# A change to a kernel

A Trainium2 kernel in raw Bass. Each change is traced through the code before it is run; then its result is given, and at the end why.

## The inputs

From the reference program:

~~~python
kernel_name = 'mk_prb_d1_jaxref_r8_3a9162'
~~~

The reference program's inputs, by name, type and shape:

~~~text
L0_attn_x: float32 [8, 512, 128]
L0_attn_norm_w: float32 [128]
L0_attn_in_proj_w: float32 [512, 128]
L0_attn_conv_w: float32 [256, 1, 4]
L0_attn_conv_b: float32 [256]
L0_attn_x_proj_w: float32 [40, 256]
L0_attn_dt_proj_w: float32 [256, 8]
L0_attn_dt_proj_b: float32 [256]
L0_attn_A_log: float32 [256, 16]
L0_attn_D_param: float32 [256]
L0_attn_out_proj_w: float32 [128, 256]
L0_ffn_w_router: float32 [8, 128]
L0_ffn_w_gate: float32 [8, 128, 352]
L0_ffn_w_up: float32 [8, 128, 352]
L0_ffn_w_down: float32 [8, 352, 128]
~~~

## The kernel

This version passes the check below. Parts that the changes do not touch are left out, as marked.

~~~python
import numpy as np
import concourse.bass as bass
from concourse import mybir
from contextlib import ExitStack
FP32 = mybir.dt.float32
FP16 = mybir.dt.float16
ALU = mybir.AluOpType
ACT = mybir.ActivationFunctionType
AX = mybir.AxisListType
def build(nc, x, norm_w, w_in, conv_w, conv_b, x_proj, dt_proj, dt_b, a_log, d_par, w_out,
          w_router, w_gu, w_dn, ident, rank8, before, tri, lanes, xn_rows, y_slots, b_rows, out):
    P = 128
    NB, T, H = 8, 512, 128
    TT = T // P
    NT = NB * TT
    NH = 2
    C = NH * P
    S = 16
    K = conv_w.shape[0]
    R = dt_proj.shape[0]
    E, F = w_gu.shape[0], w_gu.shape[2] // 2
    NF = 3
    FS = F // NF
    FW = F - (NF - 1) * FS
    FN = [FS] * (NF - 1) + [FW]
    NJ = 72
    assert NJ * P >= 2 * NT * P + E * (P - 1)
    CH = 4
    NXS = 5
# ... lines 30 to 36 stand in the diff
    NG8, NSLOT = 8, 3
    MAGIC = 12582912.0
    ctx = ExitStack()
    with ctx:
        def sb(name, shape, dt=FP32):
            return ctx.enter_context(nc.sbuf_tensor(name, shape, dt))
        def sem(name):
            return ctx.enter_context(nc.semaphore(name))
        id_sb = sb("id_sb", [P, P])
        rank_sb = sb("rank_sb", [P, E])
        nw_sb = sb("nw_sb", [P, 1])
        wk_sb = sb("wk_sb", [P, K, C])
        wz_sb = sb("wz_sb", [P, C])
        cb_sb = sb("cb_sb", [P, NH])
        xp_sb = sb("xp_sb", [P, NH, R + 2 * S])
        dtw_full = sb("dtw_sb", [2 * S + R, C])
        dtw_sb = dtw_full[2 * S:2 * S + R, :]
        dd_sb = sb("dd_sb", [P, NH, P])
        dtb_sb = sb("dtb_sb", [P, NH])
        a_sb = sb("a_sb", [P, NH, S])
        d_sb = sb("d_sb", [P, NH])
        wo_sb = sb("wo_sb", [P, NH, H])
        wr_sb = sb("wr_sb", [P, E])
        wgu_sb = [sb(f"wgu_sb{i}", [P, 2 * F]) for i in range(NW)]
        wd_sb = [sb(f"wd_sb{i}", [P, NF, H]) for i in range(NW)]
        x_sb = sb("x_sb", [P, NT, H])
# ... lines 63 to 124 left out
        b_ring = [xn_all[:, :, :].rearrange("p n h -> p (n h)")[:, i * CH * T:(i + 1) * CH * T].rearrange("p (s t) -> p s t", t=T)
                  for i in range(2)]
        c_ring = [xh_all[:, :, :].rearrange("p n h -> p (n h)")[:, i * CH * T:(i + 1) * CH * T].rearrange("p (s t) -> p s t", t=T)
# ... lines 128 to 146 left out
        DBU = bank[0:2]
        XD = bank[5]
        HT = [bank[2 + q][:, :].rearrange("p (a c) -> p a c", a=2) for q in range(2)]
        YB = bank[2:4]
        FB = bank[4:6]
        GB, UB = bank[6], bank[7]
        DAB2, DAB3 = (bank[0], bank[1]), (bank[0], bank[1], bank[5])
        XHB, LGB, MAP = bank[6], bank[7], bank[6]
        names = """in_taps in_first in_rest in_x0 in_x1 in_x2 in_x3 w_in0 w_in1 w_in2 w_in3 w_scaled ones rk_mm xs_in0 xs_in1
                   xs_in2 xs_in3 xs_in4 xt_mm xt_rdy th_rdy ga_rdy hid_rdy dn_mm ys_rdy ys_out0 ys_out1 gat0
                   gat1 gat2 gat3 gat4 gat5 gat6 gat7 gat8 gat9 gat10 gat11 gat12 gat13 gat14 gat15 yg_a yg_p yg_v comb_mm comb dbuT_a sp_corr a_ready stats_bn st rms_rt xn_w xn_out xh_w
                   xh_pe xhT_c lgmm oh_out rt top_rdy sel_rdy tot_mm tot_out rk_out slot_rdy texp_rdy lohi_rdy lo_rdy hi_set hi_rdy hi_p map_mm src_rdy
                   exp_rt x_pad acc_w g_mm u_mm bct_rdy dbu_p row_mm dbu_0 b_st b_in0 b_in1 c_in0 c_in1
                   br_mm dbu_rdy da_rdy h_rdy p_rdy acc_mm y_out y0 dd_rdy ht_rdy y_acc xc_mm x_th x_half u_rdy v_mm
                   v_out bc_mm bc_rdy z_mm z_rdy sp_exp sp_ln sp_rem sp_w sp_sum z_th delta_rdy du_rdy
                   dut_mm dut_rdy yb_mm g_rdy o_mm o_rdy o_out""".split()
        s = {k: sem(k) for k in names}
        def wait(eng, name, val):
            if val > 0:
                eng.wait_ge(s[name], val)
        SLOTS = [(1, k) for k in range(2, S)] + [(b, k) for b in (2, 3, 4) for k in range(S)] + [(5, k) for k in range(10)]
        assert len(SLOTS) == NJ
        TILE = {b * S + k: j for j, (b, k) in enumerate(SLOTS)}
        def tile(g):
            return TILE.get(g)
        ORDER = (0, 4, 5, 1, 6, 2, 7, 3)
        HOT_STEP = {9: (0, 1), 10: (2,), 11: (3,), 12: (4, 5), 13: (6,), 14: (7,)}
        MAP_STEP = {10: (0, 1), 11: (2,), 12: (3,), 13: (4, 5), 14: (6,), 15: (7,)}
        def slot_of(g):
# ... lines 176 to 182 stand in the diff
            return sum(m < n for m in BY_PE)
        def pooled_before(n):
            return sum(m < n for m in BY_POOL)
# ... lines 186 to 194 stand in the diff
                for n0 in ns:
                    AT_ACT.setdefault(b0 * S + k0 + 2, []).append(n0)
                    if b0 == NB - 1:
                        AT_POOL.setdefault(b0 * S + k0 + 1, []).append(n0)
# ... lines 199 to 206 stand in the diff
            if b < 6:
                return 2 * S * (b - 1) + m - 1
            if m >= 3:
                return 2 * S * (b - 1) + m - 2
            return 2 * S * (b - 2) + (2 * S - 1, 2 * S, 2 * S - 2 if b == 7 else 0)[m]
        def turned(b):
            return b in (0, NB - 2, NB - 1)
        block = ctx.enter_context(nc.Block())
        x_v = x.rearrange("(n p) h -> p n h", p=P)
        out_v = out.rearrange("(n p) h -> p n h", p=P)
        FIRST, REST = 16 * 5, 16 * 10
        XP = ((0, 4), (4, 12), (12, 22), (22, 32))
        @block.sync
        def _(sp):
            for i, (n0, n1) in enumerate(XP):
                if i == 1:
                    sp.wait_ge(s["in_first"], FIRST)
                sp.dma_start(x_sb[:, n0:n1, :], x_v[:, n0:n1, :]).then_inc(s[f"in_x{i}"], 16)
            for dst, src_of in ((dtw_sb, dt_proj), (wr_sb[:, :], w_router), (xp_sb[:, :, :], x_proj),
                                (a_sb[:, :, :], a_log), (rank_sb[:, :], rank8), (before_sb[:, :], before), (tri_sb[:, :, :], tri),
                                (lanes_sb[:, :], lanes), (d_sb[:, :], d_par), (wo_sb[:, :, :], w_out)):
                sp.dma_start(dst, src_of).then_inc(s["in_rest"], 16)
            for b in range(NB):
                sp.wait_ge(s["xn_w"], b * TT + TT)
                sp.dma_start(xn_rows[bass.ds(b * T, T), :].rearrange("(n p) h -> p n h", p=P),
                             xn_all[:, b * TT:(b + 1) * TT, :]).then_inc(s["xn_out"], 16)
# ... lines 233 to 246 left out
            def rows_in(b, c):
                if c == 0:
                    sp.wait_ge(s["b_st"], 16 * b)
                m = (b - 1) * (S // CH) + c
                wait(sp, "dbu_p", 2 * pooled_before(S + CH * (m - 1)))
                sp.dma_start(b_ring[c % 2], b_rows[bass.ds(b * 2 * S + c * CH, CH), :].rearrange("(a s) t -> a (s t)", a=1).to_broadcast([P, CH * T])).then_inc(s[f"b_in{c % 2}"], 16)
            def out_rows_in(b, c, first=False):
                if first:
                    sp.wait_ge(s["xh_pe"], NB)
                else:
                    wait(sp, "p_rdy", 2 * S * (b - 1) + 2 * CH * (c - 1))
                sp.dma_start(c_ring[c % 2], b_rows[bass.ds(b * 2 * S + S + c * CH, CH), :].rearrange("(a s) t -> a (s t)", a=1).to_broadcast([P, CH * T])).then_inc(s[f"c_in{c % 2}"], 16)
# ... lines 259 to 299 left out
        def raise_sum(eng, ops, b, hf):
            eng.wait_ge(s["sp_exp"], 2 * b + hf + 1)
            ops.tensor_tensor(sp_m[:, hf, :], sp_m[:, hf, :], sp_y[:, hf, :], ALU.add).then_inc(s["sp_sum"], 1)
        def correct(eng, ops, b, hf):
            eng.wait_ge(s["sp_corr"], b + 1)
            eng.wait_ge(s["sp_sum"], 2 * b + hf + 1)
            ops.tensor_tensor(sp_m[:, hf, :], sp_m[:, hf, :], sp_e[:, hf, :], ALU.subtract).then_inc(s["sp_rem"], 1)
        def remainder(eng, ops, b, halves=(0, 1)):
            for hf in halves:
                raise_sum(eng, ops, b, hf)
            for hf in halves:
                correct(eng, ops, b, hf)
        def softplus(eng, ops, b, q, halves=(0, 1)):
            eng.wait_ge(s["sp_ln"], b + 1)
            wait(eng, "da_rdy", 2 * S * (b - 1))
            for hf in halves:
                eng.wait_ge(s["sp_rem"], 2 * b + hf + 1)
                ops.tensor_tensor(delta[q][:, hf, :], sp_d[:, hf, :], sp_m[:, hf, :], ALU.add).then_inc(s["delta_rdy"], 1)
        def input_scale(eng, ops, b, q, halves=(0, 1)):
            if b == 2:
                eng.wait_ge(s["dut_mm"], 2)
            for hf in halves:
                eng.wait_ge(s["delta_rdy"], 2 * b + hf + 1)
                ops.tensor_tensor(du[q][:, hf, :], delta[q][:, hf, :], u_sb[b % 3][:, hf, :], ALU.mult).then_inc(s["du_rdy"], 1)
        @block.scalar
        def _(act):
# ... lines 326 to 334 left out
            def routing(k):
                if k == 5:
                    act.wait_ge(s["tot_mm"], 1)
                    nc.scalar.activation(totc[:, :], LGB[:, 0:2], ACT.Copy).then_inc(s["tot_out"], 1)
                if k == 6:
                    act.wait_ge(s["top_rdy"], 1)
                    nc.scalar.activation(p2[:, :], kk[:, :], ACT.Exp).then_inc(s["exp_rt"], 1)
                    act.wait_ge(s["rk_mm"], 1)
                    nc.scalar.activation(wgu_sb[2][:, 0:NT * E + E], LGB[:, 0:NT * E + E], ACT.Copy).then_inc(s["rk_out"], 1)
            root(ST_LN, slice(0, TT))
            root(ST_RMS, slice(0, TT))
            xh_out(0)
            def decay(n):
                b, k = n // S, n % S
                i = IN_SBUF.index(n)
                for hf in range(NH):
                    if i >= ND:
                        act.wait_ge(s["h_rdy"], 2 * IN_SBUF[i - ND] + hf + 1)
                    if k == 0:
                        act.wait_ge(s["delta_rdy"], 2 * b + hf + 1)
                    nc.scalar.activation(da_of(n)[:, hf, :], delta[b % 2][:, hf, :], ACT.Exp,
                                         scale=a_sb[:, hf, k:k + 1]).then_inc(s["da_rdy"], 1)
            def decay_bank(n, hf):
                b, k = n // S, n % S
                m = 2 * k + hf
                if b == 1 and k == 0:
                    act.wait_ge(s["h_rdy"], 2 * S - 1 + hf)
                else:
                    wait(act, "p_rdy", freed(b, m))
                if k == 0:
                    act.wait_ge(s["delta_rdy"], 2 * b + hf + 1)
                nc.scalar.activation(bank_of(b, m)[:, :], delta[b % 2][:, hf, :], ACT.Exp,
                                     scale=a_sb[:, hf, k:k + 1]).then_inc(s["da_rdy"], 1)
            def scaled(n):
                b, k = n // S, n % S
                q = b % 2
                if n == 1:
                    act.wait_ge(s["dut_rdy"], 2)
                elif n - 2 in BY_PE:
                    act.wait_ge(s["dbu_rdy"], 2 * turned_before(n - 1))
                else:
                    act.wait_ge(s["h_rdy"], 2 * (n - 1))
                    if b:
                        act.wait_ge(s["dut_rdy"], 2 * (b - 4))
                for t in range(TT):
                    last = nc.scalar.activation(dbuT[k % 2][:, t, :], duT[:, t, :], ACT.Copy,
                                                scale=bc_sb[q][:, t, k:k + 1])
                last.then_inc(s["dbuT_a"], 1)
            def input_turned(i):
                for c in range(2):
                    act.wait_ge(s["dut_mm"], 2 * i + c + 1)
                    nc.scalar.activation(duT[:, 2 * c:2 * c + 2, :], FB[1 - c][:, :].rearrange("p (a c) -> p a c", a=2),
                                         ACT.Copy).then_inc(s["dut_rdy"], 1)
            def step0(k):
                if k + 2 < S:
                    decay(k + 2)
                elif k + 1 == S:
                    decay_bank(S, 0)
                if 0 < k < S - 1:
                    scaled(k + 1)
                if k in z_step(0):
                    z_gate(0, k)
                if k < 4:
                    xh_out(k + 4)
                routing(k)
                if k in (1, 3):
                    silu(1, k // 2)
                if k == 5:
                    rows(1)
                if k in (6, 7):
                    magnitudes(1, k - 6)
                    vanishing(1, k - 6)
                if k == 7:
                    rounded(1)
                    corrected(1)
                if k == 11:
                    logarithm(1)
                if k in (11, 14):
                    half_tanh(2, k // 14)
            def step(b, k):
                g = b * S + k
                prev, here, nxt, nn = tile(g - 1), tile(g), tile(g + 1), tile(g + 2)
                more = b < NB - 1
                if b < 6:
                    decay_bank(g, 1)
# ... lines 420 to 435 stand in the diff
                        decay(g + 2)
                    if k == 0:
                        input_turned(2)
                    elif k + 1 < S:
                        scaled(g + 1)
                if prev is not None:
                    out_out(prev)
                if more:
                    early(b, k)
                if k in z_step(b):
                    z_gate(b, k)
                if b < 6:
                    decay_bank(g + 1, 0)
                elif b == 6 and k + 1 < S and g + 1 not in BY_PE:
                    decay_bank(g + 1, 1)
                elif b == 6 and k + 1 == S:
                    decay_bank(g + 1, 0)
                    decay_bank(g + 1, 1)
                if nxt is not None:
# ... lines 455 to 460 stand in the diff
                if more:
                    late(b, k)
# ... lines 463 to 473 stand in the diff
            def weighted(n):
                act.wait_ge(s[f"gat{n % NG}"], 32 * (n // NG + 1))
                at = yg[n // TT % 4]
# ... lines 477 to 492 stand in the diff
                nc.scalar.activation(zs_sb[:, hf, :], FB[0][:, :], ACT.Tanh, scale=0.5).then_inc(s["z_th"], 1)
            def y_evac(b):
                act.wait_ge(s["y0"], TT)
                last = b * S if b < NB - 1 else (NB - 2) * S + TURNED + 1
                for i in range(2):
                    wait(act, "acc_mm", 2 * last - 1 + i)
                    at = y_sb if b < NB - 1 else y_end
                    nc.scalar.activation(at[:, 2 * i:2 * i + 2, :], HT[i], ACT.Copy).then_inc(s["y_out"], 1)
            def slots_out(j):
                act.wait_ge(s["xt_mm"], j + 1)
                wait(act, "u_mm", j - 1)
                nc.scalar.activation(xT[j % 2][:, :], XD[:, 0:P], ACT.Copy).then_inc(s["xt_rdy"], 1)
            def gate_out(j):
                act.wait_ge(s["g_mm"], j + 1)
                wait(act, "ga_rdy", j)
                nc.scalar.activation(th[:, :], GB[0:FW, 0:NF * P], ACT.Tanh, scale=0.5).then_inc(s["th_rdy"], 1)
            def out_out(j):
                wait(act, "dn_mm", j + 1)
                wait(act, f"ys_out{j % 2}", 16 * (j // 2))
                nc.scalar.activation(ys[j % 2][:, :], XD[:, P:P + H], ACT.Copy).then_inc(s["ys_rdy"], 1)
            def silu(c, hf):
                act.wait_ge(s["xc_mm"], 2 * c + hf + 1)
                nc.scalar.activation(u_sb[c % 3][:, hf, :], FB[0 if c else hf][:, :], ACT.Silu,
                                     bias=cb_sb[:, hf:hf + 1]).then_inc(s["u_rdy"], 1)
            def half_tanh(c, hf):
                act.wait_ge(s["xc_mm"], 2 * c + hf + 1)
                wait(act, "du_rdy", 2 * (c - 2))
                at = u_sb[c % 3][:, hf, :]
                nc.scalar.activation(at, FB[1 if c == 2 else 0][:, :], ACT.Tanh, scale=0.5,
                                     bias=cbh_sb[:, hf:hf + 1]).then_inc(s["x_th"], 1)
                act.wait_ge(s["x_th"], 2 * (c - 2) + hf + 1)
                nc.scalar.activation(at, at, ACT.Identity, scale=0.5, bias=sign_sb[:, 2:3]).then_inc(s["x_half"], 1)
# ... lines 525 to 529 left out
            def magnitudes(c, hf):
                if hf == 0:
                    wait(act, "delta_rdy", 2 * c)
                act.wait_ge(s["v_mm"], 2 * c + hf + 1)
                at = FB[0 if c else hf]
                nc.scalar.activation(sp_m[:, hf, :], at[:, :], ACT.Relu, bias=dtb_sb[:, hf:hf + 1])
                nc.scalar.activation(sp_y[:, hf, :], at[:, :], ACT.Abs, bias=dtb_sb[:, hf:hf + 1]).then_inc(s["v_out"], 1)
            def vanishing(c, hf):
                act.wait_ge(s["v_out"], 2 * c + hf + 1)
                nc.scalar.activation(sp_y[:, hf, :], sp_y[:, hf, :], ACT.Exp, scale=-1.0).then_inc(s["sp_exp"], 1)
# ... lines 540 to 559 left out
            magnitudes(0, 0)
            magnitudes(0, 1)
            vanishing(0, 0)
            vanishing(0, 1)
# ... lines 564 to 574 left out
            decay(0)
            input_turned(0)
            scaled(1)
            decay(1)
# ... lines 579 to 585 left out
        def _(pool):
# ... lines 587 to 649 left out
            nc.gpsimd.tensor_copy(slot[:, :, :].rearrange("p c n -> p (c n)"), slotf[:, :]).then_inc(s["slot_rdy"], 1)
            rt(nc.gpsimd.tensor_scalar(hi[:, :], slotf[:, :], -63.5, 1.0 / P, ALU.add, ALU.mult))
            rt(nc.gpsimd.tensor_scalar(hi[:, :], hi[:, :], MAGIC, 0.0, ALU.add, ALU.add))
            rt(nc.gpsimd.tensor_scalar(hi[:, :], hi[:, :], -MAGIC, 0.0, ALU.add, ALU.add))
            rt(nc.gpsimd.tensor_scalar(lo[:, :], hi[:, :], -float(P), 0.0, ALU.mult, ALU.add))
            rt(nc.gpsimd.tensor_tensor(lo[:, :], lo[:, :], slotf[:, :], ALU.add))
            nc.gpsimd.sem_inc(s["lohi_rdy"], 1)
            for g in range(4, 8):
                if g >= 6:
                    pool.wait_ge(s["map_mm"], NG8 * (turn_of(g - 2) + 1))
                for i in range(NG8):
                    n = (g - 4) * NG8 + i
                    nc.gpsimd.tensor_scalar(hi_val[:, slot_of(g) * NG8 + i, :], lane72, hi[:, NT + n:NT + n + 1], val[:, n:n + 1],
                                            ALU.is_equal, ALU.mult).then_inc(s["hi_p"], 1)
            for e in range(E):
                rt(nc.gpsimd.tensor_scalar(tkey[:, :, e], lanes_sb[0:1, P:P + NJ], ends[1][0:1, E + e:E + e + 1], 1.0,
                                           ALU.is_ge, ALU.mult))
            tree(tsum[:, :], tkey, tred4, tred2, ALU.add)
            nc.gpsimd.tensor_scalar(texp[:, 0:NJ], tsum[:, :], float(E - 1), None, ALU.min).then_inc(s["texp_rdy"], 1)
            def load(j):
                i = j % NXS
                wait(pool, "xt_mm", j - NXS + 1)
                nc.gpsimd.indirect_dma_start(xs[i][:, :], None, xn_rows,
                                             bass.IndirectOffsetOnAxis(ap=src[:, j:j + 1], axis=0)).then_inc(s[f"xs_in{i}"], 16)
            def scaled(n):
                b, k = n // S, n % S
                if k == 0:
                    pool.wait_ge(s["du_rdy"], 2 * b + 2)
                c = k // CH
                if k % CH == 0:
                    pool.wait_ge(s[f"b_in{c % 2}"], 16 * ((b - 1) * 2 + c // 2 + 1))
                pool.wait_ge(s["h_rdy"], 2 * (n - 1))
                for hf in range(NH):
                    nc.gpsimd.tensor_tensor(dbu[k % 2][:, hf, :], du[b % 2][:, hf, :], b_ring[c % 2][:, k % CH, :],
                                            ALU.mult).then_inc(s["dbu_p"], 1)
            def step(b, k):
                g = b * S + k
                if g + 1 in BY_POOL:
                    scaled(g + 1)
                j = tile(g)
                if j is not None and j + NXS - 1 < NJ:
                    load(j + NXS - 1)
# ... lines 692 to 705 stand in the diff
                    pool.wait_ge(s["comb_mm"], group - 3)
                for c in range(2):
                    nc.gpsimd.indirect_dma_start(yg[group % 4][:, c, (n % TT) * H:(n % TT + 1) * H], None, y_slots,
                                                 bass.IndirectOffsetOnAxis(ap=slot[:, c, n:n + 1], axis=0)).then_inc(s[f"gat{n % NG}"], 16)
            def weighted(n):
                pool.wait_ge(s[f"gat{n % NG}"], 32 * (n // NG + 1))
                v = yg[n // TT % 4][:, 1, (n % TT) * H:(n % TT + 1) * H]
                nc.gpsimd.tensor_scalar(v, v, p2[:, n:n + 1], 1.0, ALU.mult, ALU.mult).then_inc(s["yg_p"], 1)
            def gathers(b, k):
                if b == NB - 1 and GATHER[b].get(k):
                    pool.wait_ge(s["h_rdy"], 2 * (S * b + k) + 1)
                for n in GATHER[b].get(k, ()):
                    gather(n)
                for n in AT_POOL.get(b * S + k, ()):
                    weighted(n)
            remainder(pool, nc.gpsimd, 1)
            softplus(pool, nc.gpsimd, 1, 1)
            input_scale(pool, nc.gpsimd, 1, 1)
            pool.wait_ge(s["dbu_rdy"], 2 * (S - 2))
            scaled(S)
            pool.wait_ge(s["xn_out"], 16 * NB)
            pool.wait_ge(s["src_rdy"], 1)
            for j in range(NXS - 1):
                load(j)
            for b in range(1, NB):
                for k in range(S):
# ... lines 732 to 739 left out
        def _(dve):
# ... lines 741 to 807 left out
            def one_hots(g):
# ... lines 809 to 812 left out
                back = {1: 0, 2: 1, 3: 2, 6: 4, 7: 5}.get(g)
# ... lines 814 to 844 left out
            def scan(b, k, hf):
                n = b * S + k
                at = bank_of(b, 2 * k + hf)[:, :]
                dve.wait_ge(s["da_rdy"], 2 * n + hf + 1)
                if n in BY_PE:
                    dve.wait_ge(s["dbu_rdy"], 2 * turned_before(n) + hf + 1)
                    inp = at
# ... lines 852 to 854 left out
                if b == NB - 1 and k == 1 and hf == 0:
                    dve.wait_ge(s["dut_rdy"], 6)
                elif b == NB - 1 and k == 1:
                    wait(dve, "p_rdy", 2 * S * (b - 1) + 1)
                nc.vector.tensor_tensor_scan(at, da_of(n)[:, hf, :] if n in IN_SBUF else at, inp, 0.0,
                                             ALU.mult, ALU.add).then_inc(s["h_rdy"], 1)
            def product(b, k, hf):
                c = k // CH
                if k % CH == 0 and hf == 0:
# ... lines 864 to 867 left out
                nc.vector.tensor_tensor(h_sb[k % 2][:, hf, :], bank_of(b, 2 * k + hf)[:, :], c_ring[c % 2][:, k % CH, :],
# ... lines 869 to 887 left out
            def unit(c, hf):
                dve.wait_ge(s["x_half"], 2 * (c - 2) + hf + 1)
                at = u_sb[c % 3][:, hf, :]
                nc.vector.scalar_tensor_tensor(at, FB[1 if c == 2 else 0][:, :], cb_sb[:, hf:hf + 1], at,
                                               ALU.add, ALU.mult).then_inc(s["u_rdy"], 1)
            def store(b, at):
                wait(dve, "o_mm", b + 1)
                a_b = acc[:, bass.ds(b * TT, TT), :]
                nc.vector.tensor_tensor(a_b, at[:, :].rearrange("p (t c) -> p t c", t=TT), a_b,
# ... lines 897 to 913 left out
            def step0(k):
                scan0(k)
                if k > 0:
                    sums(k - 1)
                if k in z_step(0):
                    z_gate(0, k)
                if k == 4:
                    choices()
                if k == 10:
                    weights()
                for r in HOT_STEP.get(k, ()):
                    one_hots(ORDER[r])
                if k in (11, 14):
                    unit(2, k // 14)
                if k == S - 1:
                    sources()
            def step(b, k):
                j = tile(b * S + k)
                scan(b, k, 0)
                if b >= 6:
                    scan(b, k, 1)
                if j is not None:
                    first_product(j)
                product(b, k, 0)
                if b < 6:
                    scan(b, k, 1)
                if j is not None:
                    second_product(j)
# ... lines 942 to 948 stand in the diff
                if k in (11, 14) and b + 2 < NB:
                    unit(b + 2, k // 14)
                if b * S + k - 1 in SUM_AT:
                    combine(SUM_AT[b * S + k - 1])
                for n in AT_ACT.get(b * S + k, ()):
                    if n < EARLY:
                        weighted(n)
            def weighted(n):
                dve.wait_ge(s[f"gat{n % NG}"], 32 * (n // NG + 1))
# ... lines 958 to 964 stand in the diff
            remainder(dve, nc.vector, 0)
            softplus(dve, nc.vector, 0, 0)
            input_scale(dve, nc.vector, 0, 0)
            dve.wait_ge(s["row_mm"], 1)
            for hf in range(NH):
                dve.wait_ge(s["du_rdy"], hf + 1)
                nc.vector.tensor_tensor(dbu[0][:, hf, :], du[0][:, hf, :], DBU[0][:, :], ALU.mult).then_inc(s["dbu_0"], 1)
            for k in range(S):
                step0(k)
            sums(S - 1)
            dve.wait_ge(s["acc_w"], NB)
            for b in range(1, NB):
                for k in range(S):
                    step(b, k)
            b = NB - 1
            combine(b)
            for hf in range(NH):
                wait(dve, "acc_mm", 2 * S * b - 1 + hf)
                dve.wait_ge(s["z_rdy"], 2 * b + 2)
                nc.vector.tensor_tensor(g_sb[:, hf, :], zs_sb[:, hf, :], YB[hf][:, :], ALU.mult).then_inc(s["g_rdy"], 1)
            dve.wait_ge(s["comb"], NB)
            for i in range(2):
                wait(dve, "o_mm", b + 1 + i)
                a_b = acc[:, b * TT + 2 * i:b * TT + 2 * i + 2, :]
                nc.vector.tensor_tensor(a_b, (GB, UB)[i][:, 0:2 * H].rearrange("p (t c) -> p t c", t=2), a_b,
                                        ALU.add).then_inc(s["o_rdy"], 1)
        @block.tensor
        def _(pe):
# ... lines 993 to 1031 left out
            def dbu_turn(b, k):
                n = b * S + k
                pe.wait_ge(s["dbuT_a"], turned_before(n) + 1)
                for hf in range(NH):
                    if b == 0:
                        wait(pe, "h_rdy", 2 * (n - 1) + hf + 1)
                        at = DBU[hf]
                    else:
                        wait(pe, "p_rdy", freed(b, 2 * k + hf))
                        at = bank_of(b, 2 * k + hf)
                    for t in range(TT):
                        last = nc.tensor.transpose(at[:, t * P:(t + 1) * P], dbuT[k % 2][:, t, hf * P:(hf + 1) * P], id_sb[:, :])
# ... lines 1044 to 1067 left out
            def accumulate(n):
                b, k = n // S, n % S
                if b == NB - 1 and k > TURNED:
# ... lines 1071 to 1091 left out
            def conv(c, hf, taps):
                at = FB[hf if c == 0 else 1 if c == 2 else 0]
                if 0 in taps:
                    if hf:
                        pe.wait_ge(s["u_rdy"], 2 * c + 1)
                    elif c in (1, 2):
                        pe.wait_ge(s["dut_rdy"], 2)
                    elif c > 2:
                        pe.wait_ge(s["o_rdy"], c - 2)
                for tap in taps:
                    last = MM(at[:, :], wk_sb[:, tap, hf * P:(hf + 1) * P], xhT[:, c, tap:tap + T],
                              start=(tap == 0), stop=(tap == K - 1))
                    if tap == K - 1:
                        last.then_inc(s["xc_mm"], 1)
            def rows(c):
                pe.wait_ge(s["u_rdy"], 2 * c + 2)
                if c == 0:
                    pe.wait_ge(s["in_rest"], REST)
                elif c == 7:
                    pe.wait_ge(s["dut_rdy"], 4)
                elif c > 1:
                    pe.wait_ge(s["z_rdy"], 2 * (c - 1))
                for hf in range(NH):
                    last = MM(FB[0][0:2 * S + R, :], xp_sb[:, hf, :], u_sb[c % 3][:, hf, :], start=(hf == 0), stop=(hf == 1))
                last.then_inc(s["br_mm"], 1)
            def steps_mm(c, hf):
                pe.wait_ge(s["bct_rdy"], c + 1)
                if c and hf:
                    pe.wait_ge(s["v_out"], 2 * c + 1)
                MM(FB[0 if c else hf][:, :], dtw_sb[:, hf * P:(hf + 1) * P], bct_full[2 * S:2 * S + R, :],
                   start=True, stop=True).then_inc(s["v_mm"], 1)
            def columns(c):
                pe.wait_ge(s["bct_rdy"], c + 1)
                pe.wait_ge(s["v_out"], 2 * c + 1 if c == 0 else 2 * c + 2)
                if c == 6:
                    pe.wait_ge(s["ys_rdy"], NJ)
                elif c:
                    pe.wait_ge(s["o_rdy"], c - 1)
                for t in range(TT):
# ... lines 1131 to 1137 stand in the diff
                    if b < NB - 1:
                        pe.wait_ge(s["v_out"], 2 * b + 4)
                    else:
                        pe.wait_ge(s["dut_rdy"], 6)
                MM(FB[0][:, :], wz_sb[:, hf * P:(hf + 1) * P], xhT[:, b, K - 1:], start=True,
                   stop=True).then_inc(s["z_mm"], 1)
            def y_turn(b):
                pe.wait_ge(s["y_out"], 2 * b + 2)
                if b == 0:
                    pe.wait_ge(s["dd_rdy"], NH)
                at = y_sb if b < NB - 1 else y_end
                for hf in range(NH):
                    for t in range(TT):
                        last = MM(YB[hf][:, t * P:(t + 1) * P], at[:, t, hf * P:(hf + 1) * P], id_sb[:, :], is_transpose=True,
                                  start=(t == 0), stop=(0 < b < NB - 1), skip_group_check=True)
                    if b == 0:
                        last = MM(YB[hf][:, :], dd_sb[:, hf, :], u_sb[0][:, hf, :], start=False, stop=True, skip_group_check=True)
                    last.then_inc(s["yb_mm"], 1)
            def gathered(b):
                last = TT * (b + 1)
                pe.wait_ge(s["yg_a"], last)
                pe.wait_ge(s["yg_v"], min(last, EARLY))
                wait(pe, "yg_p", last - EARLY)
                wait(pe, "comb", b - 1)
                for c in range(2):
                    last = MM((GB, UB)[b % 2][:, :], id_sb[:, :], yg[b % 4][:, c, :], start=(c == 0), stop=(c == 1))
                last.then_inc(s["comb_mm"], 1)
            def project(b, at):
                pe.wait_ge(s["g_rdy"], 2 * b + 2)
                for t in range(TT):
                    for hf in range(NH):
                        last = MM(at[:, t * H:(t + 1) * H], g_sb[:, hf, t * P:(t + 1) * P], wo_sb[:, hf, :],
# ... lines 1170 to 1197 left out
            def step0(k):
# ... lines 1199 to 1205 left out
                for r in MAP_STEP.get(k, ()):
# ... lines 1207 to 1216 left out
                    conv(1, 1, (2 * k - 4, 2 * k - 3))
                if k == 4:
                    rows(1)
                if k in (6, 7):
                    steps_mm(1, k - 6)
                if k == 0:
                    xh_turn(4)
                if k + 1 in z_step(0):
                    z_mm(0, k)
                if k in (9, 10):
                    conv(2, 0, (2 * k - 18, 2 * k - 17))
                if k in (12, 13):
                    conv(2, 1, (2 * k - 24, 2 * k - 23))
                if k == S - 1:
                    h_turn(k)
            def step(b, k):
                g = b * S + k
                prev, here, nxt, nn = tile(g - 1), tile(g), tile(g + 1), tile(g + 2)
                if k == 0:
                    if b > 1:
                        accumulate(g - 1)
                    if b == NB - 1:
                        input_turn(b, b % 2)
                elif g in BY_PE:
                    dbu_turn(b, k)
                if prev is not None:
# ... lines 1243 to 1254 stand in the diff
                    slots_turn(nn)
# ... lines 1256 to 1274 stand in the diff
                if g in SUM_AT:
                    gathered(SUM_AT[g])
                if k + 1 in z_step(b):
                    z_mm(b, k)
            pe.wait_ge(s["in_first"], FIRST)
            xh_turn(0)
            pe.wait_ge(s["w_scaled"], 5)
            pe.wait_ge(s["x_pad"], 2)
            pe.wait_ge(s["xhT_c"], 1)
            for hf in range(NH):
                conv(0, hf, range(K))
            rows(0)
            xh_turn(1)
            for hf in range(NH):
                steps_mm(0, hf)
            logits(0)
            MM(DBU[0][:, :], id_sb[0:2 * S, 0:1].to_broadcast([2 * S, P]), bct_full[0:2 * S, :],
               start=True, stop=True).then_inc(s["row_mm"], 1)
            columns(0)
            logits(1)
            xh_turn(2)
            input_turn(0, 0)
            logits(2)
            xh_turn(3)
            for k in range(S):
                step0(k)
# ... lines 1301 to 1366 left out
~~~

## The check

Each version is built for the chip and then run in the instruction-level simulator with its race detector on. The run must end, and the outputs must be finite and agree with the reference within bounds. A version can fail by a data race, a semaphore race, a deadlock, NaN or inf, wrong values, a read of memory that it has not written, or a refusal by the build. The simulator fills memory that was never written with NaN and refuses most reads of bytes that still belong to an earlier tile.

## Change 1, to the kernel above

~~~diff
--- before.py
+++ after.py
@@ -30,7 +30,7 @@
     NW = 4
     ND = 3
     NG = 16
-    TURNED = 11
+    TURNED, SKIPPED = 11, 8
     LN_EPS = 1e-5
     RMS_EPS = float(np.finfo(np.float32).eps)
     ST_LN, ST_RMS, ST_RSTD, ST_NORM = 7, 15, 12, 22
@@ -176,7 +176,7 @@
             return 0 if g < 4 else 1 + g % 2
         def turn_of(g):
             return ORDER.index(g)
-        BY_PE = [k for k in range(1, S)] + [6 * S + k for k in range(1, S, 2)] + [7 * S + k for k in range(2, S)]
+        BY_PE = [k for k in range(1, S)] + [6 * S + k for k in (3, 5, 6, 7, 9, 11, 12, 13, 15)] + [7 * S + k for k in range(2, S)]
         BY_POOL = [n for n in range(S, NB * S) if n not in BY_PE]
         IN_SBUF = [0] + BY_PE[:-(S - 2)] + [7 * S + 1] + BY_PE[-(S - 2):]
         def turned_before(n):
@@ -186,9 +186,9 @@
         def da_of(n):
             return da[IN_SBUF.index(n) % ND]
         GATHER = {5: {14: (0,), 15: (1,)},
-                  6: {0: (2, 3), 2: (4, 5), 4: (6,), 6: (7, 8), 8: (9,), 10: (10,), 12: (11,), 14: (12, 13)},
-                  7: {0: (14, 15), 1: (16,), 2: (17, 18), 3: (19,), 4: (20, 21), 5: (22,), 6: (23, 24), 7: (25,), 8: (26,),
-                      9: (27, 28), 10: (29,), 11: (30,), 12: (31,)}}
+                  6: {2: (2, 3), 4: (4, 5), 5: (6,), 6: (7,), 8: (8,), 10: (9,), 11: (10,), 12: (11,), 14: (12,)},
+                  7: {0: (13,), 1: (14, 15), 2: (16,), 3: (17, 18), 4: (19,), 5: (20, 21), 6: (22,), 7: (23, 24), 8: (25,),
+                      9: (26, 27), 10: (28,), 11: (29, 30), 12: (31,)}}
         AT_ACT, AT_POOL, SUM_AT = {}, {}, {}
         for b0, at in GATHER.items():
             for k0, ns in at.items():
@@ -199,8 +199,17 @@
                     if n0 % TT == TT - 1:
                         SUM_AT[b0 * S + k0 + 3] = n0 // TT
         EARLY = sum(len(ns) for b0, at in GATHER.items() if b0 < NB - 1 for ns in at.values())
+        ROWS_AT = {b: 1 if b == 6 else 0 for b in range(NB - 1)}
+        STEPS_AT = {b: (4, 6) if b == 6 else (2, 3) for b in range(NB - 1)}
+        LOG_AT = {b: 9 if b == 6 else 8 for b in range(NB - 1)}
+        PROJECT_AT = {b: 11 if b == 6 else 7 for b in range(1, NB)}
+        COLS_AT = {5: 13, 6: 14}
+        RAISE_AT, CORRECT_AT = ([{b: at[b == 6] for b in range(1, NB - 1)} for at in (((4, 5), (5, 7)), ((7, 8), (9, 10)))])
+        DELTA_AT, SCALE_AT = ([{b: at[b == 6] for b in range(1, NB - 1)} for at in (((10, 11), (11, 12)), ((12, 13), (13, 14)))])
         def z_step(b):
-            return {9: 1, 12: 0} if b == 0 else {4: 1, 6: 0}
+            return {9: 1, 12: 0} if b == 0 else {8: 1, 10: 0} if b == 6 else {4: 1, 6: 0}
+        def z_turn(b, k):
+            return list(z_step(b)).index(k)
         def bank_of(b, m):
             return DAB2[m % 2] if b < 6 else DAB3[m % 3]
         def freed(b, m):
@@ -420,16 +429,14 @@
                 elif b == 6:
                     if k == 0:
                         decay_bank(g, 1)
-                        input_turned(1)
-                        decay(g + 1)
-                        scaled(g + 1)
+                        y_evac(b - 1)
                     if k + 1 < S and g + 1 not in BY_PE:
                         decay_bank(g + 1, 0)
                 elif k == 0:
                     decay(g + 1)
-                if k == 0:
+                if k == 0 and b != 6:
                     y_evac(b - 1)
-                if b == NB - 1 and k == TURNED + 1:
+                if b == NB - 1 and k == TURNED + 2:
                     y_evac(b)
                 if b == 7:
                     if k + 2 < S:
@@ -455,6 +462,8 @@
                     gate_out(nxt)
                 if nn is not None:
                     slots_out(nn)
+                if b == 6 and k == 0:
+                    input_turned(1)
                 if b == 6 and k + 2 < S and g + 2 in BY_PE:
                     decay(g + 2)
                     scaled(g + 2)
@@ -463,11 +472,11 @@
                 for n in AT_ACT.get(g, ()):
                     weighted(n)
             def early(b, k):
-                if k == 1:
+                if k == ROWS_AT[b] + 1:
                     rows(b + 1)
-                if k in (2, 3):
-                    magnitudes(b + 1, k - 2)
-                if k == 8:
+                if k in STEPS_AT[b]:
+                    magnitudes(b + 1, STEPS_AT[b].index(k))
+                if k == LOG_AT[b]:
                     logarithm(b + 1)
                 if k in (11, 14) and b + 2 < NB:
                     half_tanh(b + 2, k // 14)
@@ -477,16 +486,16 @@
                 v = at[:, 0, (n % TT) * H:(n % TT + 1) * H]
                 nc.scalar.activation(v, v, ACT.Copy, scale=p1[:, n:n + 1]).then_inc(s["yg_a"], 1)
             def late(b, k):
-                if k in (2, 3):
-                    vanishing(b + 1, k - 2)
-                if k == 4:
+                if k in STEPS_AT[b]:
+                    vanishing(b + 1, STEPS_AT[b].index(k))
+                if k == STEPS_AT[b][1] + 1:
                     rounded(b + 1)
-                if k == 5:
+                if k == LOG_AT[b] - (1 if b == 6 else 3):
                     corrected(b + 1)
-                if k == (13 if b == 5 else 11) and turned(b + 1):
+                if k == COLS_AT.get(b):
                     columns(b + 1)
             def z_gate(b, k):
-                i, hf = int(k > 5 if b else k > 10), z_step(b)[k]
+                i, hf = z_turn(b, k), z_step(b)[k]
                 if i == 0:
                     wait(act, "g_rdy", 2 * b)
                 act.wait_ge(s["z_mm"], 2 * b + i + 1)
@@ -692,14 +701,14 @@
                 if b < NB - 1:
                     front(b + 1, (b + 1) % 2, k)
             def front(b, q, k):
-                if k in (4, 5):
-                    raise_sum(pool, nc.gpsimd, b, k - 4)
-                if k in (7, 8):
-                    correct(pool, nc.gpsimd, b, k - 7)
-                if k in (10, 11):
-                    softplus(pool, nc.gpsimd, b, q, (k - 10,))
-                if k in (12, 13):
-                    input_scale(pool, nc.gpsimd, b, q, (k - 12,))
+                if k in RAISE_AT[b - 1]:
+                    raise_sum(pool, nc.gpsimd, b, RAISE_AT[b - 1].index(k))
+                if k in CORRECT_AT[b - 1]:
+                    correct(pool, nc.gpsimd, b, CORRECT_AT[b - 1].index(k))
+                if k in DELTA_AT[b - 1]:
+                    softplus(pool, nc.gpsimd, b, q, (DELTA_AT[b - 1].index(k),))
+                if k in SCALE_AT[b - 1]:
+                    input_scale(pool, nc.gpsimd, b, q, (SCALE_AT[b - 1].index(k),))
             def gather(n):
                 group = n // TT
                 if n % TT == 0 and group >= 4:
@@ -942,7 +951,7 @@
                 product(b, k, 1)
                 if k == 0:
                     gate(b - 1)
-                if k == 8:
+                if k == PROJECT_AT[b] + 1:
                     store(b - 1, FB[0])
                 if k in z_step(b):
                     z_gate(b, k)
@@ -958,7 +967,7 @@
                 v = yg[n // TT % 4][:, 1, (n % TT) * H:(n % TT + 1) * H]
                 nc.vector.tensor_scalar(v, v, p2[:, n:n + 1], None, ALU.mult).then_inc(s["yg_v"], 1)
             def z_gate(b, k):
-                i, hf = int(k > 5 if b else k > 10), z_step(b)[k]
+                i, hf = z_turn(b, k), z_step(b)[k]
                 dve.wait_ge(s["z_th"], 2 * b + i + 1)
                 nc.vector.scalar_tensor_tensor(zs_sb[:, hf, :], zs_sb[:, hf, :], 1.0, FB[0][:, :], ALU.add,
                                                ALU.mult).then_inc(s["z_rdy"], 1)
@@ -1131,7 +1140,7 @@
                     last = nc.tensor.transpose(FB[c == 6][:, t * P:(t + 1) * P], bct_full[:, t * P:(t + 1) * P], id_sb[:, :])
                 last.then_inc(s["bc_mm"], 1)
             def z_mm(b, k):
-                i, hf = int(k > 4 if b else k > 9), z_step(b)[k + 1]
+                i, hf = z_turn(b, k + 1), z_step(b)[k + 1]
                 if i:
                     pe.wait_ge(s["z_rdy"], 2 * b + 1)
                 else:
@@ -1243,12 +1252,12 @@
                     down(prev)
                 if here is not None:
                     up(here)
-                if k == (S - 1 if b < NB - 1 else TURNED):
+                if k == (S - 1 if b < NB - 1 else SKIPPED):
                     skip(b)
+                if b == NB - 1 and k == TURNED + 2:
+                    y_turn(b)
                 if k > 0:
                     accumulate(g - 1)
-                    if b == NB - 1 and k == TURNED + 1:
-                        y_turn(b)
                 if nxt is not None:
                     gate(nxt)
                 if nn is not None:
@@ -1256,19 +1265,19 @@
                 if k == 0:
                     y_turn(b - 1)
                 if b < NB - 1:
-                    if k == 0:
+                    if k == ROWS_AT[b]:
                         rows(b + 1)
-                    if k in (1, 2):
-                        steps_mm(b + 1, k - 1)
+                    if k + 1 in STEPS_AT[b]:
+                        steps_mm(b + 1, STEPS_AT[b].index(k + 1))
                     if b + 2 < NB and k in (9, 10):
                         conv(b + 2, 0, (2 * k - 18, 2 * k - 17))
                     if b + 2 < NB and k in (12, 13):
                         conv(b + 2, 1, (2 * k - 24, 2 * k - 23))
-                    if k == (12 if b == 5 else 10) and turned(b + 1):
+                    if k + 1 == COLS_AT.get(b):
                         columns(b + 1)
                     if b == 5 and k == S - 1:
                         input_turn(6, 0)
-                if k == 7:
+                if k == PROJECT_AT[b]:
                     pe.wait_ge(s["w_scaled"], 7)
                     pe.wait_ge(s["z_rdy"], 2 * b + 2)
                     project(b - 1, FB[0])
~~~

### Trace

1. Hunks in order.
- Constants: adds `SKIPPED = 8`.
- `BY_PE` in block 6 becomes k = 3, 5, 6, 7, 9, 11, 12, 13, 15. This moves `IN_SBUF`, `BY_POOL`, `da`, `dbuT`, `dbu_rdy` and `dbu_p` counts.
- `GATHER`: gathers n 2..31 at new steps, so `AT_ACT`, `AT_POOL`, `SUM_AT`, `EARLY` change.
- New tables for rows, steps, log, project, columns, raise, correct, delta and scale; `z_step(6)` becomes {8: 1, 10: 0}.
- ACT `step`: block 6, k = 0 does `y_evac(5)` early and loses `input_turned(1)`, `decay`, `scaled`; `y_evac(7)` moves to k = 13.
- ACT: `input_turned(1)` returns after `slots_out`, touching `FB` and `duT`.
- ACT `early`, `late`, `z_gate` use the tables.
- Pool `front` uses the tables.
- DVE `store` and `z_gate` steps change.
- PE: `z_mm` index, `skip(7)` at 8, `y_turn(7)` at 13 before `accumulate`, and table-driven rows, steps, columns, project.

2. Does `BY_PE` still agree with the scaled counts? ACT block 6 scales `g + 2` when it is in `BY_PE`: k = 1 gives 99, k = 3 gives 101, k = 4 gives 102, k = 5 gives 103, k = 7 gives 105, then 107, 108, 109, and k = 13 gives 111. That is list order, so `turned_before(n) + 1` on `dbuT_a` matches each transpose.

3. Can `dbuT[k % 2]` be overwritten too soon? For 99, `n - 2` = 97 is not in `BY_PE`, so the wait is `h_rdy` >= 196; parity 1 was last read for n = 97. For 103, the wait is `dbu_rdy` through 101. For 108, the wait is `h_rdy` >= 214, past scan 106, the last parity-0 user. For 109, it is through 107. For 114 it is `h_rdy` >= 226, past 108. Closed by `act.wait_ge(s["h_rdy"], 2 * (n - 1))`.

4. Do `da_rdy` increments stay in n order, and is the `da` ring safe? At g = 97 ACT emits 98 in the banks, then 99 in SBUF. At g = 98, `g + 1` = 99 is skipped. At g = 99 it emits 100 then 101; at 100 it emits 102. The order holds. `decay(103)` is index 19 and waits for index 16, n = 99, at step 101. Index 22 (108) waits for 103, index 25 (113) for 108. All of these scans are earlier.

5. Banks of step 97, now a Pool step. At b = 6, k = 0 the ACT code runs `decay_bank(g, 1)` (m = 1, bank 1), `y_evac(b - 1)`, then `if k + 1 < S and g + 1 not in BY_PE: decay_bank(g + 1, 0)`. For g + 1 = 97, k = 1, hf = 0, m = 2, and `DAB3[m % 3]` is `bank[5]`. Its wait is `p_rdy` >= `freed(6, 2)` = 2·16·4 + 0 = 128, the end of block 4.

6. What lives in bank 5 then? PE runs `input_turn(6, 0)` at step (5, 15). `input_turned(1)` waits `dut_mm` >= 3 and reads `FB[1 - c]`; for c = 0 that is `FB[1]` = `bank[5]`, since `FB = bank[4:6]`. The body of `input_turn` is left out, but the reading side is printed. The old order copied this bank out before anything of step 97 touched it, and 97 had its decay in SBUF.

7. Is the copy still ahead of the decay? No: `input_turned(1)` now stands after `decay_bank(97, 0)` and `decay_bank(97, 1)`, near the end of the step. The exponential for the first half of step 97 fills all 512 columns of bank 5, where the transposed `du` still waits.

8. Is PE's write itself ordered with the decay? `y_evac(5)` waits `acc_mm` to 160, from `accumulate(95)`, which PE issues at step (6, 0), after `input_turn(6, 0)`. The Trainium skill's page on TensorE says matmuls complete in program order, so the decay follows the turn. That pair closes; the overwrite is then definite.

9. Is the later ACT read ordered against the new users of bank 5? `input_turned(1)` waits only on `dut_mm`. Between the exponential's write and this read nothing waits for `da_rdy` 195: `decay_bank(97, 1)` waits `p_rdy` >= 161, product (96, 0), which rests on `da_rdy` 194. Thus even the same-engine write and read have no completion wait in the printed lines.

10. DVE `scan(6, 1, 0)` writes `at = bank_of(6, 2)` = bank 5 in place after `da_rdy` >= 195, which the exponential supplies. Apart from the `dbu_rdy` wait for steps in `BY_PE`, where 97 is not, its other printed waits concern block 7 only: `if b == NB - 1 and k == 1 and hf == 0: dve.wait_ge(s["dut_rdy"], 6)`. That line guards this same bank in block 7, and no block-6 counterpart is printed. `y_turn(5)` and hence `gate(5)` need `y_out`, which ACT raises before `input_turned(1)`. Pool's `scaled(97)` waits on `du_rdy`, `b_in` and `h_rdy`, none from the copy. So the ACT read of bank 5 and the DVE scan write are unordered. Lines 852 to 854 are left out, and they hold the input branch for steps not in `BY_PE`. The PSUM page of the Trainium skill states that two engines on one bank and quadrant at once is an error, so this is a hazard as well as an overwrite.

11. Block 7's end. `y_evac(7)` waits `acc_mm` 215 and 216, that is 96 + 12 steps, k = 0..11; PE issues `accumulate` of k = 11 at step 12. At step 13 `y_turn(7)` waits `y_out` 16 and precedes `accumulate` of k = 12, the first with `k > TURNED`. HT and YB share banks 2 and 3, and this order is correct. `skip(7)` at 8 falls between accumulations 6 and 7; its body is left out.

12. FB[0] in block 6: `rows(7)` at PE step 1 waits `dut_rdy` 4, supplied by ACT at step 0; `steps_mm` at 3 and 5; z at 7 and 9, the first after `v_out` 16; project at 11, store at 12. PE and ACT steps pair up with no cycle seen.

13. Gathers: `EARLY` = 2 + 11 = 13. n = 16 at (7, 2) needs `comb_mm` 1 from step (6, 5); n = 28 at (7, 10) needs 4, from (7, 4). Pool's tables cover b - 1 = 1..6, which is what `front` asks.

14. Ranking. Certain on every schedule: the exponential that overwrites bank 5 is issued before `input_turned(1)` copies it, so half of `duT` for block 6 cannot reliably receive `du`. With that come the unordered ACT write and read, and the ACT read against the DVE scan write of bank 5. The detector should meet the missing order at step (6, 0) to (6, 1), before outputs are compared. The forecast is a data race, with wrong values as the alternative if the detector stays silent.

Verdict before the run: it fails with a data race (chance of passing: 4 in 100).

### Result

The version failed with a data race.

~~~text
RaceCondition: Single-core race (core 0)
READ(bank5) without proper synchronization with prior op WRITE(bank5) which is Activation instruction #620, but this READ is only synchronized with Activation instructions through #617.
Prior Instruction I-3237 : ACT Activation wait:S[p_rdy]>=128 out=[dt.float32@bank5_set:[[512, 128], [1, 512]]] in=[dt.float32@delta0_set:[[1024, 128], [1, 512]], 0, dt.float32@a_sb_set+1:[[32, 128], [1, 1]], 0] func=ActivationFunctionType.Exp  update:S[da_rdy]++1
Current Instruction I-3241 : ACT Activation wait:S[dut_mm]>=3 out=[dt.float32@du_t_set:[[1024, 128], [1, 512]]] in=[dt.float32@bank5_set:[[512, 128], [1, 512]], 0, 1, 0] func=ActivationFunctionType.Copy  update:S[dut_rdy]++1
~~~

## Trying a fix

Steps 5 to 9 of the trace found the reported fault: I-3237, with `p_rdy` >= 128, is `decay_bank(97, 0)` filling bank5; I-3241, with `dut_mm` >= 3, is the late `input_turned(1)`, synchronized through #617 when the write is #620. The copy must precede that decay. `scaled(110)` also lacks its `b_in1` wait, since 108 left `BY_POOL`.

~~~diff
--- before.py
+++ after.py
@@ -431,4 +431,6 @@
                         decay_bank(g, 1)
                         y_evac(b - 1)
+                        input_turned(1)
+                        act.wait_ge(s["dut_rdy"], 4)
                     if k + 1 < S and g + 1 not in BY_PE:
                         decay_bank(g + 1, 0)
@@ -463,6 +465,4 @@
                 if nn is not None:
                     slots_out(nn)
-                if b == 6 and k == 0:
-                    input_turned(1)
                 if b == 6 and k + 2 < S and g + 2 in BY_PE:
                     decay(g + 2)
@@ -686,5 +686,5 @@
                     pool.wait_ge(s["du_rdy"], 2 * b + 2)
                 c = k // CH
-                if k % CH == 0:
+                if k % CH == 0 or n - 1 not in BY_POOL:
                     pool.wait_ge(s[f"b_in{c % 2}"], 16 * ((b - 1) * 2 + c // 2 + 1))
                 pool.wait_ge(s["h_rdy"], 2 * (n - 1))
~~~

`dut_rdy` >= 4 completes both copies before the decay writes bank5, and `da_rdy` then orders the DVE scan. PE issues the turn before `accumulate(95)`, so `y_evac(5)` ahead of the copy makes no cycle. Pool now waits for the fourth chunk of block 6 at n = 110, with a count of 192. The remaining risk is a left-out body, such as `skip`, `combine` or `rounded`, that relied on an old step number. Chance of passing: 76 in 100.

The patched version passed the check.

The run confirms that the patched version passes; it was not run on a chip. The patch cures both faults and keeps the early `y_evac(5)`. It gives up the late place of the copy. `dut_rdy` >= 4 is more than bank 5 needs, since count 3 covers its copy. The new Pool condition also repeats the 192 test at n = 106 on `b_in0`. No run tested the Pool hunk alone, so the second fault is read from the code and not shown by a run.

## Why change 1 failed

The rule is the code's own data flow, with the message's demand that a dependence be synchronized: a bank's last read must come before its next write. In the earlier kernel the copy came first, and `decay(g + 1)` put step 97's decay in SBUF.

For the second fault, a read of a ring needs a wait for the DMA that fills it; before the change, step 108 on Pool made that wait.

A chip would be harmed too (not run): the Trainium skill says ScalarE's queue is strict FIFO, so the exponential is issued before the copy and `duT` cannot reliably receive `du`.

The trace in hindsight. The forecast was right. Steps 5 to 7 decided it, and step 9 named the reported write and read.

Step 10 is false: "Pool's `scaled(97)` waits on `du_rdy`, `b_in` and `h_rdy`". Here k = 1, so only `h_rdy` >= 192 is tested. Step 1's "gathers n 2..31 at new steps" is too wide: n = 7, 11, 12, 27, 30 and 31 keep their steps, which does not bear on the failure.

The trace missed the second fault, the unguarded read of `b_ring[1]` by `scaled(110)`. The patched version mends it, but that race was not reported in any run.

Step 6 noted that the body of `input_turn` was left out; the printed `dut_mm` >= 3 read settles the doubt. Step 10's ACT-against-DVE hazard was not reported; the restored order removes it.

To carry over. When a step moves from SBUF operands to a PSUM bank, list what still waits in that bank and keep its last read ahead of the first new write, with a wait or a chain of waits that orders the two. When steps leave an engine, check that a wait made only at every fourth step is still executed there.
